# A change to a kernel

A Trainium2 kernel in raw Bass. Each change is traced through the code before it is run; then its result is given, and at the end why.

## The kernel

This version passes the check below. Parts that the changes do not touch are left out, as marked.

~~~python
from contextlib import ExitStack
import math
import concourse.bass as bass
from concourse import mybir
F32 = mybir.dt.float32
F16 = mybir.dt.float16
BF16 = mybir.dt.bfloat16
I32 = mybir.dt.int32
U8 = mybir.dt.uint8
F8 = mybir.dt.float8e3
ALU = mybir.AluOpType
ACT = mybir.ActivationFunctionType
AX = mybir.AxisListType
P = 128
D = 32
M = 8
LOG_P = 7
EPS = 1e-5
BIG = 1e30
DEEP = -200.0
GRP = 56
SUB = 28
CAP = 32
HL, HR = 2 * GRP, GRP
RC = 12
RUN = 7
CELL_ONE = 4.0
def shapes(n_nodes, n_edges):
    nj = -(-n_nodes // P)
    t = -(-(-(-n_edges // P)) // 784) * 784
    return nj, t
def chain(engine, sem, start):
    count = [0]
    def link(instruction):
        count[0] += 1
        instruction.then_inc(sem, 1)
        engine.wait_ge(sem, start + count[0])
    return link, count
def gnn_kernel(nc, x, src, dst, emb_t, attr3, attr5, edge_w, edge_w1, l0_w, lam, cheb_w, cheb_b,
               gat_ws, gat_bs, gat_wd, gat_bd, gat_attn, w1, w2, out):
    NJ = x.shape[1]
    T = src.shape[1]
    ROWS = P * NJ
    EP = P * T
    C_SUM = 98
    C_MSG = 56
    assert T % (2 * C_SUM) == 0 and T % (2 * C_MSG) == 0
    JB = 14
    BLOCKS = NJ // JB
    assert NJ % JB == 0 and JB * (D + 1) <= 512
    BT = T // GRP
    assert BT * GRP == T and GRP % SUB == 0 and SUB < CAP < GRP < 2 * CAP
    NS = T // SUB
    CHUNKS = BT + NJ
    ROUNDS = [list(range(c, min(c + RC, CHUNKS))) for c in range(0, CHUNKS, RC)]
    CELLS = CHUNKS * P * ROWS
    SPARE = -(-CELLS // 2 ** 18) * 2 ** 18
    assert EP <= 2 ** 18
    LAST_W = len(ROUNDS[-1])
    LAST_C = ROUNDS[-1][0]
    assert NJ % RUN == 0 and all((c * 171) >> 11 == c // RC for c in range(CHUNKS))
    SLOTS = 4
    TX = HL + T + HR
# ... lines 64 to 70 stand in the diff
    top = ExitStack()
    with top:
        def keep(name, shape, dt=F32):
            return top.enter_context(nc.sbuf_tensor(name, shape, dt))
        level = {}
        def signal(name):
            sem = top.enter_context(nc.semaphore(name))
            level[id(sem)] = 0
            return sem
        def at(sem, count):
            return level[id(sem)] + count
        def close(sem, count):
            level[id(sem)] += count
        src_rows = nc.dram_tensor("src_rows", [P, T], I32).ap()
        table_l0 = nc.dram_tensor("table_l0", [ROWS, 112], F32).ap()
        table = nc.dram_tensor("table", [ROWS, D], F32).ap()
        table_fd = nc.dram_tensor("table_fd", [ROWS, D], F32).ap()
        scanned_rows = nc.dram_tensor("scanned_rows", [EP, D], F32).ap()
        gat_rows = nc.dram_tensor("gat_rows", [EP, D + 2], F32).ap()
        start_rows = nc.dram_tensor("start_rows", [EP, D], F32).ap()
        hidden = nc.dram_tensor("hidden", [P, T, 16], F32).ap()
        unit = nc.dram_tensor("unit", [P, T // C_MSG, 3, C_MSG], F32).ap()
        adj = nc.dram_tensor("adj", [SPARE + EP, 1], U8).ap()
        adj_flat = adj.rearrange("n a -> (n a)")
        ov_rows = nc.dram_tensor("ov_rows", [ROWS, D], F32).ap()
        over_rows = nc.dram_tensor("over_rows", [P * BT, D], F32).ap()
        cell_rows = nc.dram_tensor("cell_rows", [EP], I32).ap()
        worth_rows = nc.dram_tensor("worth_rows", [EP], U8).ap()
        dense_rows = nc.dram_tensor("dense_rows", [ROWS, D], F32).ap()
        x_cur = keep("x_cur", [P, NJ, D])
        same = keep("same", [P, T])
        end_i = keep("end_i", [P, NJ], I32)
        start_i = keep("start_i", [P, NJ], I32)
        nonempty = keep("nonempty", [P, NJ])
        dinv = keep("dinv", [P, NJ])
        cross_lo = keep("cross_lo", [P, P])
        cross_hi = keep("cross_hi", [P, NJ])
        first_f = keep("first_f", [P, 1])
        last_f = keep("last_f", [P, 1])
        first_row = keep("first_row", [P, 1], I32)
        ident = keep("ident", [P, P])
        ones = keep("ones", [P, P])
        iota_f = keep("iota_f", [P, P])
        eps = keep("eps", [P, 1])
        tail = keep("tail", [P, D + 1])
        fill = keep("fill", [P, D])
        lam_c = keep("lam_c", [P, 6])
        agg = keep("agg", [P, NJ * (D + 1)])
        spread = keep("spread", [P, NJ * (D + 1)])
        stat = keep("stat", [P, NJ, 4])
        sq = keep("sq", [P, NJ, D])
        osame = keep("osame", [P, NS])
# ... lines 123 to 128 stand in the diff
        w_terms = keep("w_terms", [P, 3 * 16 * M], F16)
        w_vec = keep("w_vec", [P, 16 * M], BF16)
        w_unit = keep("w_unit", [P, 2])
        ident_h = keep("ident_h", [P, P], F16)
        ident_b = keep("ident_b", [P, P], BF16)
        key = spread[:, 0:TX].bitcast(I32)
        own_cell = sq[:].rearrange("p j f -> p (j f)")[:, 0:T].bitcast(I32)
        spare = sq[:].rearrange("p j f -> p (j f)")[:, T:2 * T].bitcast(I32)
        repeat = agg[:, 0:T // 2].bitcast(BF16)
        later = agg[:, T // 2:T].bitcast(BF16)
        equal = agg[:, T:T + (T + GRP) // 2].bitcast(BF16)
        s_in = signal("s_in")
        s_v = signal("s_v")
        s_pool = signal("s_pool")
        s_pe = signal("s_pe")
        s_act = signal("s_act")
        s_vdone = signal("s_vdone")
        s_write = signal("s_write")
        agg_blank = signal("agg_blank")
        s_agg = signal("s_agg")
        adj_zero = signal("adj_zero")
        keys_made = signal("keys_made")
# ... lines 151 to 157 stand in the diff
        s_tp = signal("s_tp")
        s_xt = signal("s_xt")
        s_mm = signal("s_mm")
        s_ev = signal("s_ev")
        free = [signal(f"free{b}") for b in range(2)]
        cells_in = [signal(f"cells_in{b}") for b in range(SLOTS)]
        cells_used = signal("cells_used")
        split = signal("split")
        evicted = signal("evicted")
        crossed_made = signal("crossed_made")
        crossed_free = signal("crossed_free")
        over_put = signal("over_put")
        over_turned = signal("over_turned")
        over_summed = signal("over_summed")
        rows_out = signal("rows_out")
        sums_blank = signal("sums_blank")
        extra_in = signal("extra_in")
        over_out = signal("over_out")
        over_back = signal("over_back")
        loaded = [signal(f"loaded{b}") for b in range(2)]
        stored = [signal(f"stored{b}") for b in range(2)]
        def gather_signals(tag):
            return [signal(f"gathered_{tag}{b}") for b in range(2)]
        def row_gather(pool, dest, table_ap, index):
            return pool.indirect_dma_start(out=dest, out_offset=None, in_=table_ap,
                                           in_offset=bass.IndirectOffsetOnAxis(ap=index, axis=0))
        def scans(v, buf, mask, carry, n):
            for f in range(n):
                last = v.tensor_tensor_scan(buf[:, :, f], mask, buf[:, :, f], carry[:, f:f + 1],
                                            ALU.mult, ALU.add)
            return last
        def prepare(lo_f, hi_f, iota_b):
            with ExitStack() as st:
                def sb(name, shape, dt=F32):
                    return st.enter_context(nc.sbuf_tensor(name, shape, dt))
                dst_x = sb("dst_x", [P, TX], I32)
                src_x = sb("src_x", [P, TX], I32)
                dst_f = sb("dst_f", [P, TX])
                dst_lo = sb("dst_lo", [P, TX], I32)
                dst_hi = sb("dst_hi", [P, TX], I32)
                src_lo = sb("src_lo", [P, TX], I32)
                src_hi = sb("src_hi", [P, TX], I32)
                over_f = src_lo[:].bitcast(F32)
                place_t = sb("place_t", [P, TX], I32)
                place_p = sb("place_p", [P, TX], I32)
                chunk = sb("chunk", [P, TX], I32)
                turn = sb("turn", [P, TX], I32)
                step = src_hi[:].bitcast(F32)
                part_f = sb("part_f", [P, TX])
                iota_i = sb("iota_i", [P, P], I32)
                prev_i = sb("prev_i", [P, 1], I32)
                next_i = sb("next_i", [P, 1], I32)
                pn = sb("pn", [P, 4])
                oc = sb("oc", [P, 4])
                orow = sb("orow", [P, NS])
                wb = sb("wb_l0", [P, 4 * 112])
                l0_rows = sb("l0_rows", [P, NJ, 112])
                xt = [sb(f"xt{b}", [P, P]) for b in range(2)]
                pt = [st.enter_context(nc.psum_tensor(f"pt{b}", [P, 512], F32)) for b in range(2)]
                po = [st.enter_context(nc.psum_tensor(f"po{b}", [P, 512], F32)) for b in range(2)]
                R3 = 1.0 / math.sqrt(3.0)
                R6 = 1.0 / math.sqrt(6.0)
                x_in = signal("x_in")
                w_zero = signal("w_zero")
                w_in = signal("w_in")
                w_scaled = signal("w_scaled")
                w_copied = signal("w_copied")
                PIECES = 5
                mid = slice(HL, HL + T)
                heads = slice(HL, HL + T, SUB)
                with nc.Block() as block:
                    @block.gpsimd
                    def _(pool):
                        nc.gpsimd.memset(dst_x[:], ROWS - 1).then_inc(s_pool, 1)
                        nc.gpsimd.memset(src_x[:], ROWS - 1).then_inc(s_pool, 1)
                        nc.gpsimd.memset(prev_i[:], -1).then_inc(s_pool, 1)
                        nc.gpsimd.memset(next_i[:], -1).then_inc(s_pool, 1)
                        nc.gpsimd.iota(iota_i[:], [[1, P]], base=0, channel_multiplier=0).then_inc(s_pool, 1)
                        nc.gpsimd.memset(ones[:], 1.0).then_inc(s_pool, 1)
                        nc.gpsimd.memset(eps[:], EPS).then_inc(s_pool, 1)
                        nc.gpsimd.iota(place_t[:].rearrange("p (t g) -> p t g", g=GRP), [[1, TX // GRP], [0, GRP]],
                                       base=-(HL // GRP), channel_multiplier=BT).then_inc(s_pool, 1)
                        pool.wait_ge(s_pool, 8)
                        nc.gpsimd.affine_select(out=ident[:], in_=ones[:], compare_op=ALU.is_equal, fill=0.0,
                                                base=0, pattern=[[-1, P]], channel_multiplier=1).then_inc(s_pool, 1)
# ... lines 243 to 303 left out
                    def _(v):
# ... lines 305 to 348 left out
                        e = slice(HL - GRP, TX)
                        V.tensor_tensor(over_f[:, e], dst_f[:, e], dst_f[:, HL - 2 * GRP:TX - GRP], ALU.is_equal)
                        link(V.scalar_tensor_tensor(part_f[:, e], place_t[:, e], -float(BT), dst_hi[:, e], ALU.add, ALU.subtract))
                        link(V.tensor_tensor(part_f[:, e], part_f[:, e], over_f[:, e], ALU.mult))
                        link(V.scalar_tensor_tensor(chunk[:, e], dst_hi[:, e], float(BT), part_f[:, e], ALU.add, ALU.add))
# ... lines 354 to 474 left out
        OV_R = (BT - 1) // RC
# ... lines 476 to 480 left out
        DYN0 = RC * (OV_R + 2) - 1 - BT
# ... lines 482 to 491 left out
        def dense_pass(tag, number, table_sb, back, cells, finish, more=False, normed=None, scatters=None):
            LOAD0 = number * PASS_LOADS
            OV_END = BT - OV_R * RC
            ORDER = AS_READY if scatters else PLAIN
            BACK = N_R if scatters else OV_R + 4
# ... lines 497 to 500 left out
            with ExitStack() as st:
                def sb(name, shape, dt=F32):
                    return st.enter_context(nc.sbuf_tensor(f"{name}_{tag}", shape, dt))
                parts = sb("parts", [P, NJ, D, 3], BF16)
                over = sb("over", [P, BT, D])
                sums = sb("sums", [P, NS, D])
                block_heads = sums[:].rearrange("p (t a) f -> p t a f", a=GRP // SUB)[:, :, 0, :]
                acc = [st.enter_context(nc.psum_tensor(f"acc_{tag}{b}", [P, RC // HELD, 512], F32)) for b in range(2)]
                crossed = [st.enter_context(nc.psum_tensor(f"crossed_{tag}{b}", [P, 512], F32)) for b in range(2)]
                summed = agg[:, 0:NJ * D].rearrange("p (j f) -> p j f", f=D)
                complete = [max(ORDER.index((BT + j) // RC) for j in range(k * JB, (k + 1) * JB)) for k in range(BLOCKS)]
                with nc.Block() as block:
                    @block.sync
                    def _(sp):
                        if scatters:
                            chunks = {0: RC, OV_R: BT, N_R - 1: BT}
                            for r in range(1, OV_R):
                                chunks[r] = RC * (r + 1)
                            for k, r in enumerate(by_node):
                                chunks[r] = sp.value_load(need_i[0:1, k:k + 1], min_val=1, max_val=BT)
                            for i, r in enumerate(ORDER):
                                sp.wait_ge(scattered, chunks[r])
                                for g in range(SLICES):
                                    cell_load(sp, cells, LOAD0 + i * SLICES + g, ORDER)
                        else:
                            for n in range(SLOTS, PASS_LOADS):
                                cell_load(sp, cells, LOAD0 + n)
                        if more:
                            for n in range(PASS_LOADS, PASS_LOADS + SLOTS):
                                cell_load(sp, cells, LOAD0 + n)
                        if normed:
                            write_blocks(sp, out, x_cur, 2, 2)
                    @block.tensor
                    def _(pe):
                        def cross(k):
                            pe.wait_ge(over_summed, at(over_summed, 2))
                            if k >= 2:
                                pe.wait_ge(crossed_free, at(crossed_free, k - 1))
                            nc.tensor.matmul(crossed[k % 2][:, 0:JB * D], ocross_lo[:], spread[:, k * JB * D:(k + 1) * JB * D],
                                             start=True, stop=True).then_inc(crossed_made, 1)
                        for t, r in enumerate(ORDER):
                            m = len(ROUNDS[r])
                            if t >= 2:
                                pe.wait_ge(evicted, at(evicted, t - 1))
                            for g in range(SLICES):
                                n = LOAD0 + t * SLICES + g
                                pe.wait_ge(cells_in[n % SLOTS], 16 * (n // SLOTS + 1))
                                if t == 0 and g % 2 == 0:
                                    pe.wait_ge(split, at(split, g // 2 + 1))
                                for i in range(RUN):
                                    j = g * RUN + i
                                    moving = parts[:, j, :, :].rearrange("p f t -> p (f t)")
                                    for c in range(m):
                                        h = c % HELD
                                        last = nc.tensor.matmul(acc[t % 2][:, c // HELD, h * 3 * D:(h + 1) * 3 * D],
                                                                cells[n % SLOTS][:, (i * m + c) * P:(i * m + c + 1) * P], moving,
                                                                start=(j == 0 and h == 0), stop=(j == NJ - 1 and (h == HELD - 1 or c == m - 1)))
                                last.then_inc(cells_used, 1)
                                if t == BACK and 2 <= g < 2 + BLOCKS:
                                    cross(g - 2)
                        if BACK == N_R:
                            for k in range(BLOCKS):
                                cross(k)
                    @block.scalar
                    def _(act):
                        act.dma_start(dense_rows.rearrange("(p j) f -> p j f", p=P), table_sb[:]).then_inc(rows_out, 16)
                        act.wait_ge(evicted, at(evicted, ORDER.index(OV_R) + 1))
                        with nc.allow_non_contiguous_dma(reason="sums of blocks, in rows"):
                            act.dma_start(over_rows.rearrange("(c p) f -> p c f", p=P), over[:]).then_inc(over_put, 16)
                        act.wait_ge(over_put, at(over_put, 16))
                        act.dma_start(over[:], over_rows.rearrange("(p t) f -> p t f", p=P)).then_inc(over_turned, 16)
                        act.wait_ge(over_out, at(over_out, 16 * NS))
                        act.dma_start(back[:], ov_rows.rearrange("(p j) f -> p j f", p=P)).then_inc(over_back, 16)
                        if normed:
                            for k in range(BLOCKS):
                                norm_root(act, block_of(k), at(s_vdone, 1 + 2 * k))
                    @block.gpsimd
                    def _(pool):
                        if scatters:
                            cell, worth = scatters
                            scatter_cells(pool, cell, worth, NEXT, T)
# ... lines 582 to 595 stand in the diff
                                                    oob_is_err=False).then_inc(over_out, 16)
                    @block.vector
                    def _(v):
                        V = nc.vector
                        link, count = chain(v, s_v, at(s_v, 0))
                        V.memset(sums[:], 0.0).then_inc(sums_blank, 1)
                        for k in range(BLOCKS):
                            js = block_of(k)
                            x, rest = table_sb[:, js, :], summed[:, js, :]
                            link(V.tensor_scalar(parts[:, js, :, 0], x, CELL_ONE, None, ALU.mult))
                            link(V.scalar_tensor_tensor(rest, x, CELL_ONE, parts[:, js, :, 0], ALU.mult, ALU.subtract))
                            link(V.tensor_copy(parts[:, js, :, 1], rest))
                            link(V.tensor_tensor(rest, rest, parts[:, js, :, 1], ALU.subtract))
                            V.tensor_copy(parts[:, js, :, 2], rest).then_inc(split, 1)
                        v.wait_ge(split, at(split, BLOCKS))
                        def parts_added(dest, i, lo, hi):
                            whole = (hi - lo) // HELD
                            for b, k, m in ((lo // HELD, whole, HELD), (hi // HELD, 1, hi % HELD)):
                                if k * m:
                                    first = b * HELD - lo
                                    last = V.tensor_reduce(
                                        dest[:, first:first + k * m, :].rearrange("p (b c) f -> p b (c f)", c=m),
                                        acc[i % 2][:, b:b + k, 0:m * 3 * D].rearrange("p b (g t) -> p b g t", t=3), AX.X, ALU.add)
                            return last
                        for step, n in STEPS:
                            if step == "cross":
                                v.wait_ge(crossed_made, at(crossed_made, n + 1))
                                if n == 0:
                                    v.wait_ge(over_back, at(over_back, 16))
                                V.tensor_tensor(back[:, block_of(n), :], back[:, block_of(n), :],
                                                crossed[n % 2][:, 0:JB * D].rearrange("p (j f) -> p j f", f=D), ALU.add).then_inc(crossed_free, 1)
                                v.wait_ge(crossed_free, at(crossed_free, n + 1))
                                if complete[n] < BACK:
                                    finish(v, link, n)
                                continue
                            v.wait_ge(cells_used, LOAD0 + SLICES * (n + 1))
                            r = ORDER[n]
                            c0, m = ROUNDS[r][0], len(ROUNDS[r])
                            if r < OV_R:
                                parts_added(over[:, c0:c0 + m, :], n, 0, m).then_inc(evicted, 1)
                            elif r > OV_R:
                                parts_added(summed[:, c0 - BT:c0 - BT + m, :], n, 0, m).then_inc(evicted, 1)
                            else:
                                parts_added(over[:, c0:BT, :], n, 0, OV_END)
                                parts_added(summed[:, 0:RC - OV_END, :], n, OV_END, m).then_inc(evicted, 1)
                                v.wait_ge(extra_in, at(extra_in, 16 * NS))
                                link(V.tensor_tensor(sums[:], sums[:], by_col(extra[:]), ALU.mult))
                                v.wait_ge(over_turned, at(over_turned, 16))
                                link(V.tensor_tensor(block_heads, block_heads, over[:], ALU.add))
                                for f in range(D):
                                    last = V.tensor_tensor_scan(sums[:, :, f], osame[:], sums[:, :, f], 0.0, ALU.mult, ALU.add)
                                last.then_inc(over_summed, 1)
                                v.wait_ge(over_summed, at(over_summed, 1))
                                V.tensor_tensor(spread[:, 0:NJ * D].rearrange("p (j f) -> p j f", f=D),
                                                ocross_hi[:].rearrange("p (j a) -> p j a", a=1).to_broadcast([P, NJ, D]),
                                                sums[:, NS - 1:NS, :].to_broadcast([P, NJ, D]), ALU.mult).then_inc(over_summed, 1)
                            if n == BACK - 1:
                                v.wait_ge(evicted, at(evicted, n + 1))
                                v.wait_ge(rows_out, at(rows_out, 16))
                            for k in range(BLOCKS):
                                if complete[k] == n >= BACK:
                                    v.wait_ge(evicted, at(evicted, n + 1))
                                    finish(v, link, k)
                        close(s_v, count[0])
                if normed:
                    close(s_vdone, 2 * BLOCKS)
                    close(s_act, BLOCKS)
                    close(s_write, 16 * BLOCKS)
                for sem, count in ((split, BLOCKS), (evicted, N_R), (crossed_made, BLOCKS),
# ... lines 665 to 690 stand in the diff
        def l0_pass(lo_f, hi_f, cell, worth):
            CH = C_MSG
            SUBS = 4
            HOTS = 2
            CS = CH // SUBS
            STACK = 8
            TILES = CH // STACK
            HALVES = ((0, 4), (4, 3))
            assert CS * SUBS == CH and STACK * TILES == CH and STACK * 10 <= P and sum(n for _, n in HALVES) == TILES
            gathered = gather_signals("l0")
            A = 1.0 / math.sqrt(10.0)
            B = 1.0 / math.sqrt(30.0)
            with ExitStack() as st:
                def sb(name, shape, dt=F32):
                    return st.enter_context(nc.sbuf_tensor(name, shape, dt))
                own_worth = sb("own_worth", [P, T], F8)
                idx = [sb(f"idx_l0{b}", [P, CH], I32) for b in range(2)]
                rows = [sb(f"g_l0{b}", [P, CH, 112]) for b in range(2)]
                a3 = [sb(f"a3_{b}", [P, CH, 3]) for b in range(2)]
                a5 = [sb(f"a5_{b}", [P, CH, 5]) for b in range(2)]
                s0 = [sb(f"s0_{b}", [P, CH]) for b in range(2)]
                scalar_sum = sb("scalar_sum", [P, CH, M])
                def term(flat):
                    return flat.rearrange("p (t o k) -> p t o k", o=M, k=3)
                terms = [term(sb(f"term{k}", [P, CH * 24])[:]) for k in range(2)]
                zf = sb("zf_l0", [P, D, CH])
                mask = sb("mask_l0", [P, D, CH])
                same0 = sb("same0_l0", [P, 1])
                msg = sb("msg_l0", [P, CH, D])
                ends_y = stat[:].rearrange("p j f -> p (j f)")[:, 24:24 + 2 * CH].rearrange("p (t a) -> p t a", a=2)
                squares = sb("squares", [P, CH, 3])
                length = sb("length", [P, CH])
                direction = [sb(f"direction{b}", [P, 3, CH]) for b in range(2)]
                lower = sb("lower", [P, P])
                zeros = sb("zeros", [P, CH * D])
                zero_b = sb("zero_b", [P, P], BF16)
                lo1 = [sb(f"lo1_{b}", [P, CS, P], BF16) for b in range(HOTS)]
                hi1 = [sb(f"hi1_{b}", [P, CS, NJ], BF16) for b in range(HOTS)]
                cnt = sb("cnt", [P, NJ])
                cum = sb("cum", [P, 4, NJ])
                marks = sb("marks", [P, BT - 1])
                passed = sb("passed", [P, len(ROUNDS), BT - 1])
                wd = sb("wd", [STACK * 10, STACK * 16])
                emb_s = [sb(f"emb_s{b}", [STACK * 10, TILES * P]) for b in range(2)]
                hid = sb("hid", [P, CH, 16])
                acc = st.enter_context(nc.psum_tensor("acc_l0", [P, 4 * 512], F32))
                p_h = st.enter_context(nc.psum_tensor("p_h", [P, 512], F32))
                p_bm = st.enter_context(nc.psum_tensor("p_bm", [P, 512], F32))
                p_cnt = st.enter_context(nc.psum_tensor("p_cnt", [P, 512], F32))
                p_sv = st.enter_context(nc.psum_tensor("p_sv", [P, 512], F32))
                p_cum = p_cnt[:, 128:128 + 2 * NJ].rearrange("p (a n) -> p a n", a=2)
                acc_edge = acc[:, 0:CH * D].rearrange("p (t f) -> p t f", f=D)
                bm = p_bm[:, 0:9 * CH].rearrange("p (t n) -> p t n", n=9)
                s_p = p_sv[:, 0:CH]
                v_p = p_sv[:, CH:4 * CH].rearrange("p (t k) -> p t k", k=3)
                iota_p = p_sv[:, 4 * CH:4 * CH + P]
                one_hot = signal("one_hot")
                counted = signal("counted")
                h_in = [signal(f"h_in{b}") for b in range(2)]
                h_made = signal("h_made")
                h_free = signal("h_free")
                h_out = signal("h_out")
                zero_out = signal("zero_out")
                w1_in = signal("w1_in")
                len_made = signal("len_made")
                len_root = signal("len_root")
                unit_out = [signal(f"unit_out{b}") for b in range(2)]
                row_used = signal("row_used_l0")
                prep_made = signal("prep_made")
                prep_free = signal("prep_free")
                acc_made = signal("acc_made")
                turned_l0 = signal("turned_l0")
                mask_l0 = signal("mask_l0")
                summed_l0 = signal("summed_l0")
                msg_out = signal("msg_out")
                z = scanned_rows.rearrange("(p t) f -> p t f", p=P)
                zero_dest = start_rows.rearrange("(p t) f -> p (t f)", p=P)
                LINKS = 32
                n = T // CH // 2
                n_chunks = T // CH
# ... lines 771 to 775 left out
                assert GRP == 2 * n_chunks
# ... lines 777 to 782 left out
                src_i = part(T).bitcast(I32).rearrange("p (h s) -> p h s", s=SUB)
# ... lines 784 to 804 left out
                def count_shift(link, k):
                    w = T + GRP
                    link(nc.vector.tensor_tensor(equal[:, 0:w], key[:, HL - GRP:HL + T].bitcast(F32),
                                                 key[:, bass.ds(HL - GRP + k, w)].bitcast(F32), ALU.is_equal))
                    nc.vector.tensor_tensor(later, later, equal[:, GRP:w], ALU.add)
                    return nc.vector.tensor_tensor(repeat, repeat, equal[:, bass.ds(GRP - k, T)], ALU.add)
                with nc.Block() as block:
                    @block.sync
                    def _(sp):
# ... lines 814 to 841 left out
                        with nc.allow_non_contiguous_dma(reason="cells by edges, in runs of 56"):
                            sp.dma_start(cell[:].rearrange("p (c t) -> p c t", t=GRP),
                                         cell_rows.rearrange("(c p t) -> p c t", p=P, t=GRP)).then_inc(cells_turned, 16)
                            sp.dma_start(worth[:].bitcast(U8).rearrange("p (c t) -> p c t", t=GRP),
                                         worth_rows.rearrange("(c p t) -> p c t", p=P, t=GRP)).then_inc(cells_turned, 16)
# ... lines 847 to 857 left out
                    def _(pool):
# ... lines 859 to 861 left out
                        nc.gpsimd.iota(spare, [[1, T]], base=0, channel_multiplier=T)
                        nc.gpsimd.affine_select(out=lower[:], in_=ones[:], compare_op=ALU.is_ge, fill=0.0,
                                                base=0, pattern=[[1, P]], channel_multiplier=-1).then_inc(s_pool, 1)
# ... lines 865 to 873 left out
                    def _(v):
# ... lines 875 to 994 left out
                        link(V.tensor_scalar(marks[:], iota_f[:, 1:BT], float(P * GRP), None, ALU.mult))
                        link(V.tensor_tensor(passed[:, 0:N_DYN, :],
                                             cum[:, 2, DYN0:DYN0 + RC * (N_DYN - 1) + 1:RC].rearrange("p (r a) -> p r a", a=1).to_broadcast([P, N_DYN, BT - 1]),
                                             marks[:].rearrange("p (a c) -> p a c", a=1).to_broadcast([P, N_DYN, BT - 1]), ALU.is_gt))
# ... lines 999 to 1030 left out
                        link(V.tensor_scalar(col(16).bitcast(I32), col(15).bitcast(I32), 0x7F800000, None, ALU.bitwise_and))
                        link(V.tensor_scalar(col(17).bitcast(I32), col(16).bitcast(I32), -1.0, 2130706432.0, ALU.mult, ALU.add))
# ... lines 1033 to 1157 left out
        def residual_norm_stage(tag, cells, number, scale_table=False, weights=None, scatters=None):
            with ExitStack() as st:
                banks = [st.enter_context(nc.psum_tensor(f"pc_{tag}{b}", [P, 512], F32)) for b in range(2)]
                with nc.Block() as block:
                    @block.gpsimd
                    def _(pool):
                        fetch_sums(pool, agg[:, 0:NJ * D].rearrange("p (j f) -> p j f", f=D), scanned_rows)
                        if scatters:
                            cell, worth = scatters
                            scatter_cells(pool, cell, worth, HEAD, NEXT)
                    @block.sync
                    def _(sp):
# ... lines 1170 to 1172 left out
                        if not scatters:
# ... lines 1174 to 1342 left out
        def gat_pass(m_last):
# ... lines 1344 to 1347 left out
            with ExitStack() as st:
                def sb(name, shape, dt=F32):
                    return st.enter_context(nc.sbuf_tensor(name, shape, dt))
                idx = [sb(f"idx_gat{b}", [P, CH], I32) for b in range(2)]
# ... lines 1352 to 1641 left out
        def l2_pass():
# ... lines 1643 to 1654 left out
            with ExitStack() as st:
# ... lines 1656 to 1659 left out
                idx = [sb(f"idx_l2{b}", [P, CH], I32) for b in range(2)]
# ... lines 1661 to 1741 left out
                with nc.Block() as block:
                    @block.sync
                    def _(sp):
# ... lines 1745 to 1774 left out
                        def phase(c, b, index=True, start=True):
                            other = 1 - b
                            next_hidden(c + 1, other)
                            if index:
# ... lines 1779 to 1804 left out
                        phase(NC - 3, 1, index=False)
                        phase(NC - 2, 0, index=False, start=False)
# ... lines 1807 to 2038 left out
                    def _(v):
# ... lines 2040 to 2137 left out
                        def one_chunk(c, b, times, first=False, second=False, more=True):
# ... lines 2139 to 2141 left out
                            for pr in range(PRS):
# ... lines 2143 to 2158 left out
                                if not first and pr in STEPS:
                                    message(c - 1, other, here - other, STEPS.index(pr), second)
# ... lines 2161 to 2180 left out
        with ExitStack() as edges:
            cell = edges.enter_context(nc.sbuf_tensor("cell", [P, T], I32))
            worth = edges.enter_context(nc.sbuf_tensor("worth", [P, T], F8))
# ... lines 2184 to 2189 left out
            with ExitStack() as st:
# ... lines 2191 to 2195 left out
                residual_norm_stage("l0", cells, 0, scale_table=True, weights=weights, scatters=(cell, worth))
                for r, x0 in enumerate((x_cur, h)):
                    dense_pass(f"cheb{r}a", 2 * r, sq, back, cells, step_finish(x0, x1, back), more=True,
                               scatters=None if r else (cell, worth))
# ... lines 2200 to 2211 left out
def kernel(**inputs):
# ... lines 2213 to 2217 left out
    NJ, T = shapes(n_nodes, n_edges)
# ... lines 2219 to 2247 left out
~~~

## The check

Each version is built for the chip and then run in the instruction-level simulator with its race detector on. The run must end, and the outputs must be finite and agree with the reference within bounds. A version can fail by a data race, a semaphore race, a deadlock, NaN or inf, wrong values, a read of memory that it has not written, or a refusal by the build. The simulator fills memory that was never written with NaN and refuses most reads of bytes that still belong to an earlier tile.

## Change 1, to the kernel above

~~~diff
--- before.py
+++ after.py
@@ -64,7 +64,6 @@
     assert TX % GRP == 0 and P * BT <= 32 * P and C_MSG == GRP
     HEAD, NEXT, PAUSE = 6 * GRP, 6 * GRP + 24, (BT - 8) * GRP
     PACED = [*range(HEAD // GRP), *range(PAUSE // GRP, BT)]
-    UNPACED = [c for c in range(BT) if c not in PACED]
     PAIR = 2
     assert GRP % 2 == 0 and C_MSG % (2 * PAIR) == 0
     GROUPS = [(4 * g, min(4, NJ - 4 * g)) for g in range(-(-NJ // 4))]
@@ -123,6 +122,7 @@
         orow_i = keep("orow_i", [P, NS], I32)
         need_i = keep("need_i", [P, len(ROUNDS)], I32)
         extra = keep("extra", [P, NS])
+        spacer = keep("spacer", [P, 16], I32)
         extra_i = keep("extra_i", [P, NS], I32)
         ocross_lo = keep("ocross_lo", [P, P])
         ocross_hi = keep("ocross_hi", [P, NJ])
@@ -151,7 +151,6 @@
         cells_put = signal("cells_put")
         cells_turned = signal("cells_turned")
         adj_out = [signal(f"adj_out{b}") for b in range(2)]
-        paced_out = [signal(f"paced_out{k}") for k in range(2)]
         scattered = signal("scattered")
         fetched = [signal(f"fetched{k}") for k in range(BLOCKS)]
         s_scatter = signal("s_scatter")
@@ -582,14 +581,14 @@
                         pool.wait_ge(rows_out, at(rows_out, 16))
                         pool.wait_ge(sums_blank, at(sums_blank, 1))
                         for t in range(NS):
-                            if t and t % 4 == 0 and not scatters:
+                            if t and t % 2 == 0 and not scatters:
                                 pool.wait_ge(cells_used, LOAD0 + t // 2)
                             pool.indirect_dma_start(out=sums[:, t, :], out_offset=None, in_=dense_rows,
                                                     in_offset=bass.IndirectOffsetOnAxis(ap=extra_i[:, t:t + 1], axis=0),
                                                     bounds_check=ROWS - 1, oob_is_err=False).then_inc(extra_in, 16)
                         pool.wait_ge(over_summed, at(over_summed, 1))
                         for t in range(NS):
-                            if t and t % 4 == 0 and not scatters:
+                            if t and t % 2 == 0 and not scatters:
                                 pool.wait_ge(cells_used, LOAD0 + (OV_R + 1) * SLICES + t // 2)
                             pool.indirect_dma_start(out=ov_rows, out_offset=bass.IndirectOffsetOnAxis(ap=orow_i[:, t:t + 1], axis=0),
                                                     in_=sums[:, t, :], in_offset=None, bounds_check=ROWS - 1,
@@ -665,26 +664,17 @@
                                    (crossed_free, BLOCKS), (over_put, 16), (over_turned, 16), (over_summed, 2), (over_out, 16 * NS), (over_back, 16), (rows_out, 16), (sums_blank, 1), (extra_in, 16 * NS)):
                     close(sem, count)
         def chunk_landed(pool, c):
-            if c in PACED:
-                for k in range(2):
-                    pool.wait_ge(paced_out[k], 8 * GRP * (PACED.index(c) + 1))
-            else:
-                u = UNPACED.index(c)
-                pool.wait_ge(adj_out[u % 2], 16 * GRP * (u // 2 + 1))
+            pool.wait_ge(adj_out[c % 2], 16 * GRP * (c // 2 + 1))
             pool.sem_inc(scattered, 1)
         def scatter_cells(pool, cell, worth, first, last):
             for t in range(first, last):
                 c = t // GRP
+                done = adj_out[c % 2]
                 if c in PACED:
-                    n = PACED.index(c) * GRP + t % GRP
-                    done = paced_out[n % 2]
-                    if n >= 2:
-                        pool.wait_ge(done, 16 * (n // 2))
-                else:
-                    done = adj_out[UNPACED.index(c) % 2]
+                    nc.gpsimd.iota(spacer[:], [[0, 16]], base=0, channel_multiplier=0)
                 pool.indirect_dma_start(out=adj, out_offset=bass.IndirectOffsetOnAxis(ap=cell[:, t:t + 1], axis=0),
                                         in_=worth[:, t:t + 1].bitcast(U8), in_offset=None).then_inc(done, 16)
-                if c and t % GRP == (2 if c in PACED and c - 1 in PACED else GRP - 1):
+                if c and t % GRP == GRP - 1:
                     chunk_landed(pool, c - 1)
             if last == T:
                 chunk_landed(pool, BT - 1)
~~~

### Trace

1. Hunks in order.
 - `UNPACED` goes; `HEAD`, `NEXT`, `PAUSE`, `PACED` stay.
 - A persistent SBUF tensor `spacer`, [P, 16] I32, is added: 64 bytes a partition.
 - The two semaphores `paced_out` go.
 - In `dense_pass`, the Pool loops over `t in range(NS)` wait on `cells_used` every second trip instead of every fourth, in the gather into `sums` and in the scatter to `ov_rows`, only when `not scatters`.
 - `chunk_landed` waits only on `adj_out[c % 2]`. `scatter_cells` counts every scatter on `adj_out[c % 2]`, drops the waits inside paced chunks, issues an iota into `spacer` before each paced scatter, and calls `chunk_landed(c - 1)` always at `t % GRP == GRP - 1`.

2. Numbers. `assert GRP == 2 * n_chunks` with `n_chunks = T // CH` and GRP = 56 gives 28 chunks, so T = 1568, BT = 28, NS = 56. `HEAD` = 336, `NEXT` = 360, `PAUSE` = 1120. `PACED` is chunks 0 to 5 and 20 to 27. OV_R = 27 // 12 = 2. `NJ` is not printed. `sq` must hold `T:2 * T` = 3136 words of NJ * 32, so NJ >= 98, and NJ is a multiple of 14. With NJ = 98 there are 126 chunks, 11 rounds, and 14 slices of RUN = 7, if `SLICES` is NJ / RUN (its line is left out).

3. Does the new count on `adj_out` let a wait pass early? Chunk 0 adds 56 * 16 = 896 to `adj_out[0]`; chunk 1 adds 896 to `adj_out[1]`. At t = 111 (c = 1, t % 56 = 55), after that trip's scatter, `chunk_landed(0)` waits for `adj_out[0] >= 896`. Chunk 2, the next user of `adj_out[0]`, starts at t = 112, after this wait in the same Pool stream. So only chunk 0 can have raised it, and 896 is the full sum. The Trainium skill page on DMA warns that two DMAs in flight sharing one semaphore make a partial count meaningless; here the wait is for the total of everything issued on it.

4. Middle trip: t = 391 (c = 6, t % 56 = 55) calls `chunk_landed(5)`: `adj_out[1] >= 896 * 3` = 2688, made by chunks 1, 3 and 5. Chunk 7 begins at t = 392. Last trip: t = 1567 calls `chunk_landed(26)` for 896 * 14 = 12544 on `adj_out[0]` (chunks 0, 2, ..., 26), and `if last == T` then calls `chunk_landed(27)` for 12544 on `adj_out[1]`. Both are reached exactly. A count of 12544 is twice the old greatest, 6272; no semaphore ceiling is printed.

5. Is the split into three calls still whole? The middle call is HEAD to NEXT, t = 336 to 359, and the last is NEXT to T, t = 360 to 1567. The call for 0 to HEAD lies in left-out lines. Chunk 5 lands in the third call, as it did before, since c = 6 took GRP - 1 there too. Chunk 4 lands at t = 335, at the end of the first section. `scattered` ends at 28 = BT, one per chunk, in order. No chunk is skipped.

6. Does the reader still have its order? The sync engine waits `sp.wait_ge(scattered, chunks[r])` with values such as 12, 24, 28. `pool.sem_inc(scattered, 1)` follows the wait of step 3, and landings are sequential, so `scattered >= k` means chunks 0 to k - 1 landed. Signals for paced chunks whose next chunk is paced too come later than before, by 53 trips, which delays loads. Could that delay form a cycle? The Pool's waits in `scatter_cells` depend only on DMAs it has issued, so each is met. In this pass `scatters` is set, so the later Pool loops skip the `cells_used` waits. No cycle there.

7. What did the removed waits guard besides pace? `pool.wait_ge(done, 16 * (n // 2))` held the in-flight scatters to a few. Without it up to 112 may be outstanding before the first landing wait. Chunks 6 to 19 of the passing code already behaved so: 56 scatters per chunk, with a landing wait for the previous chunk only at the end of the next. Ring capacity is thus asked for no more scatters than in those chunks, although other traffic around the first section is not printed. `cell` and `worth` belong to the outer `edges` stack, and the final landing waits follow all their reads. Scatters to equal cells, if they exist, would be a matter of the cell numbers, which come from unchanged lines; free-running scatters were already used across fourteen chunks.

8. The added iota: `nc.gpsimd.iota(spacer[:], [[0, 16]], base=0, channel_multiplier=0)`. Legal? Output is SBUF I32, [P, 16] against a pattern of 16; a step of 0 is also used for `place_t`. The skill lists iota as GPSIMD's own operation. Nothing reads `spacer`, so NaN fill is irrelevant. Its name is a persistent tensor, so no earlier tile shares its bytes.

9. Do consecutive iotas race with each other? They write the same bytes with no semaphore between them. Every write comes from the one Pool queue. The skill's GPSIMD page says core k starts instruction N+1 as soon as it finishes its share of N, and that the missing barrier matters for partitions a different core wrote. Here core k writes its own 16 partitions each time, so the two writes to a byte are in order. The neighbouring scatter reads `cell` and `worth` and writes `adj`; none touches `spacer`. The passing code's `nc.gpsimd.iota(spare, ...)` carries no semaphore either, but it is not rewritten in printed lines, so it does not settle how the detector views a same-queue rewrite. A small doubt stays.

10. Do the denser waits in `dense_pass` deadlock? In the gather loop the last wait is t = 54: LOAD0 + 27, where t = 52 gave LOAD0 + 26. The vector engine needs all of `extra_in` at round OV_R. The order of `PLAIN` is left out; take the worst case, OV_R first. The vector engine evicts t = 0 before waiting for `extra_in`, and PE's wait at t = 2 is for one eviction, so PE may finish t = 0, 1 and 2, which is 42 slices at NJ = 98. 27 is within reach. The cell loads are on the sync engine and pace themselves by unprinted lines of `cell_load`.

11. The second loop's last wait is LOAD0 + 42 + 27 = 69, formerly 68. Round 4 covers slices 57 to 70, so both values fall in the same round. Inside a round PE waits only for `cells_in`, apart from `split` at t = 0 and the crossing at t == BACK = 6. The scatter's completion feeds `over_out`, then `over_back`, which the vector engine needs at `cross` n == 0; its matmul is made at t = 6, after round 4. If NJ is larger, SLICES grows and the slack grows. `STEPS` is left out, but a cross of block 0 needs `crossed_made`, hence PE past round 4. No cycle.

12. Could these waits be met by different increments? `cells_used` is raised only by `last.then_inc(cells_used, 1)` on PE, which the skill says finishes matmuls in program order. Each value names one slice.

13. Names and space. No printed line after the change uses `UNPACED` or `paced_out`. Two semaphores fewer are needed. 64 bytes a partition is small; the total cannot be formed from the printed lines.

14. Weighing: no certain fault appears. The riskiest new access is the repeated write of `spacer` with no semaphore, closed by the single Pool queue and per-core ownership of partitions; second is the removal of pacing, closed by `pool.wait_ge(adj_out[c % 2], 16 * GRP * (c // 2 + 1))`, which is a full count at each use. The forecast is a pass, with a race report on `spacer` as the leading alternative.

Verdict before the run: it passes the check (chance of passing: 74 in 100).

### Result

The version failed with a data race.

~~~text
RaceCondition: Single-core race (core 0)
WRITE(spacer) without proper synchronization with prior op WRITE(spacer) which is Pool instruction #1589, but this WRITE is only synchronized with Pool instructions through #20.
Prior Instruction I-5452 :  PL Iota wait:S[cells_turned]>=32 out=[dt.int32@spacer_set:[[16, 128], [1, 16]]] pattern=[[0, 16]] base=0 channel_multiplier=0 
Current Instruction I-5456 :  PL Iota out=[dt.int32@spacer_set:[[16, 128], [1, 16]]] pattern=[[0, 16]] base=0 channel_multiplier=0 
~~~

## Why change 1 failed

Another version passed the same check. Against the failing version:

~~~diff
--- before.py
+++ after.py
@@ -122,7 +122,7 @@
         orow_i = keep("orow_i", [P, NS], I32)
         need_i = keep("need_i", [P, len(ROUNDS)], I32)
         extra = keep("extra", [P, NS])
-        spacer = keep("spacer", [P, 16], I32)
+        spacer = keep("spacer", [P, P], I32)
         extra_i = keep("extra_i", [P, NS], I32)
         ocross_lo = keep("ocross_lo", [P, P])
         ocross_hi = keep("ocross_hi", [P, NJ])
@@ -151,6 +151,7 @@
         cells_put = signal("cells_put")
         cells_turned = signal("cells_turned")
         adj_out = [signal(f"adj_out{b}") for b in range(2)]
+        spaced = signal("spaced")
         scattered = signal("scattered")
         fetched = [signal(f"fetched{k}") for k in range(BLOCKS)]
         s_scatter = signal("s_scatter")
@@ -671,7 +672,10 @@
                 c = t // GRP
                 done = adj_out[c % 2]
                 if c in PACED:
-                    nc.gpsimd.iota(spacer[:], [[0, 16]], base=0, channel_multiplier=0)
+                    n = PACED.index(c) * GRP + t % GRP
+                    if n:
+                        pool.wait_ge(spaced, n)
+                    nc.gpsimd.iota(spacer[:], [[0, P]], base=0, channel_multiplier=0).then_inc(spaced, 1)
                 pool.indirect_dma_start(out=adj, out_offset=bass.IndirectOffsetOnAxis(ap=cell[:, t:t + 1], axis=0),
                                         in_=worth[:, t:t + 1].bitcast(U8), in_offset=None).then_inc(done, 16)
                 if c and t % GRP == GRP - 1:
~~~

The message names the pair: two `spacer` writes, I-5452 and I-5456, both Pool iotas. The added line `nc.gpsimd.iota(spacer[:], [[0, 16]], base=0, channel_multiplier=0)` runs on every paced trip, rewrites all 128 partitions and increments nothing. I-5452 carries the wait `cells_turned>=32`; the next iota carries none. The scatter between them increments `adj_out`, which the Pool first waits on in `chunk_landed(0)` at t = 111. So at the second write nothing shows the first complete: the checker counts Pool as synchronized only through #20, while the prior write is #1589.

The deciding rule, as the message shows it for Pool: a same-queue rewrite by a later Pool instruction needs a wait or an explicit drain that shows the earlier write complete.

The repair adds `.then_inc(spaced, 1)` and, before each later iota, `pool.wait_ge(spaced, n)`. `n` equals the iotas already issued: 335 for the last of chunk 5, 336 for the first of chunk 20. That is a real ordering, so the reported race is removed, not hidden. Widening the pattern to P does not bear on it.

On a chip, not run, the race looks harmless. Both iotas have one start partition, so each Q7 core rewrites its own partitions, the values are the same zeros, and no printed line reads `spacer`.

The trace in hindsight. Step 9 found the right pair. Its "so the two writes to a byte are in order" argues about the chip and says nothing of what the race detector accepts; the step left that open with "A small doubt stays". Step 8 rightly set the NaN question aside because nothing reads `spacer`; that does not cover the race, since a write against a write needs no reader. Step 14 is false: it took core ownership as an ordering the check would accept, calling the access "closed by the single Pool queue and per-core ownership of partitions".

The printed code showed the convention. In `prepare` the Pool fills `ones`, then executes `pool.wait_ge(s_pool, 8)` before its own `affine_select` reads it, on the same partitions. `chain` likewise waits after every linked vector instruction. The new iota has no increment and no wait on the iota before it, and `spacer` is rewritten on the very next trip.

The trace named no second fault.

To carry over. When a change puts an instruction into a loop that rewrites one fixed SBUF buffer, even as a dummy that nothing reads, check that before each write a wait or an explicit drain shows the write before it complete; one Pool queue and the same partitions do not satisfy the race detector.
